# A change to a kernel

A Trainium2 kernel in raw Bass. Each change is traced through the code before it is run; then its result is given, and at the end why.

## The inputs

The reference program's inputs, by name, type and shape:

~~~text
L0_attn_x: float32 [2, 1024, 128]
L0_attn_qkv_w: float32 [384, 128]
L0_attn_qkv_b: float32 [384]
L0_attn_out_w: float32 [128, 128]
L0_attn_out_b: float32 [128]
L0_ffn_ln1_weight: float32 [128]
L0_ffn_ln1_bias: float32 [128]
L0_ffn_ln2_weight: float32 [128]
L0_ffn_ln2_bias: float32 [128]
L0_ffn_qkv_weight: float32 [256, 128]
L0_ffn_proj_weight: float32 [128, 128]
L0_ffn_router_weight: float32 [128, 8]
L0_ffn_moe_w1: float32 [8, 128, 512]
L0_ffn_moe_w2: float32 [8, 512, 128]
~~~

## The kernel

This version passes the check below. Parts that the changes do not touch are left out, as marked.

~~~python
from contextlib import ExitStack
import concourse.bass as bass
from concourse import mybir
F32 = mybir.dt.float32
BF16 = mybir.dt.bfloat16
U32 = mybir.dt.uint32
ALU = mybir.AluOpType
ACT = mybir.ActivationFunctionType
AX = mybir.AxisListType
P = 128
S = 2
N = 1024
D = 128
H = 16
DH = D // H
NB = N // P
NT = S * NB
# ... lines 18 to 24 left out
SCALE = float(DH) ** -0.5
# ... lines 26 to 29 left out
K_MAX = ROW_MAX
K_EXP = ROW_MAX + PARTS
SLOTS = 4
# ... lines 33 to 35 left out
V_BANK = (2, 7, 6, 0)
TURN_BANK = (4, 5, 3, 4)
W_BANK, LATE_BANK, LAST_BANK = 3, 1, 2
TC = 4
UNITS_C = H // 2
UNITS = NT // TC * UNITS_C
# ... lines 42 to 49 left out
SMALL = 3
EXPERTS = 8
TOP = 2
CAP = 640
CT = CAP // P
F = 512
FT = F // P
KV = 8
# ... lines 58 to 69 stand in the diff
 STATS2, ROOT2, X2, T2, LOGITS, LESS_MAX, EXP_LOGITS, ROUTE_A, ROUTE_B, RANK, SLOT, SCATTER0, SCATTER1, SCATTER2,
 SCATTER3, FOLD) = range(33)
STAGES = FOLD + 1
ENTRIES = (PROJECT, T1, QKV_MM, ATT_T, PROJECT2, T2, LOGITS, RANK, FOLD)
FIRST_AT = {RECIP_A: 3, RECIP_B: 4, TURN: 5, PROJECT: 6, HID: 6, STATS0: 6, ROOT0: 7, X1: 7, L1: 9, T1: 10, QKV_MM: 11,
# ... lines 75 to 154 left out
def body(nc, t):
    with ExitStack() as ctx:
        def sb(name, shape, dt=F32):
            return ctx.enter_context(nc.sbuf_tensor(name, shape, dt))
        def sem(name):
            return ctx.enter_context(nc.semaphore(name))
        ps = ctx.enter_context(nc.psum_tensor("ps", [P, 8, 512], F32))
        x_tok, ident = sb("x_tok", [P, NT, D]), sb("ident", [P, P])
# ... lines 163 to 170 left out
        before, ones = sb("before", [P, P], BF16), sb("ones", [P, P], BF16)
        expert_rank, expert_base = sb("expert_rank", [P, TC * EXPERTS]), sb("expert_base", [P, TC * EXPERTS])
        to_row = sb("to_row", [P, TOP, NT])
        zeros, blank = sb("zeros", [P, 8 * D]), sb("blank", [P, CT, XW])
# ... lines 175 to 186 left out
        slope_eye = sb("slope_eye", [P, H, P], BF16)
        v_unit = sb("v_unit", [P, SLOTS, NB, 4, 32])
# ... lines 189 to 194 left out
        qkv = sb("qkv", [P, NT, QKV])
        x_t = qkv[:, 0:8, :].rearrange("p a n -> p (a n)")
        proj = qkv[:, 8:12, :].rearrange("p (b a) n -> p b (a n)", b=2)
        rest = qkv[:, 12:16, :].rearrange("p (b a) n -> p b (a n)", b=2)
        got = qkv
# ... lines 200 to 205 stand in the diff
        l1 = sb("l1", [P, 2, TC, D])
        prod_mix = sb("prod_mix", [P, 2, TC, 2, D])
        prod, mix = prod_mix[:, 0], prod_mix[:, 1]
        less, weighed = (a.rearrange("p b t d -> p (b t d)")[:, 0:2 * D].rearrange("p (b d) -> p b d", b=2)
                         for a in (mix, prod))
        row_of = [sb(f"row_of{k}", [P, NT, XW]) for k in range(TOP)]
        stats = sb("stats", [P, 2, TC, 6])
        mv = [sb(f"mv{i}", [P, NT, 2]) for i in range(3)]
        last_stats = sb("last_stats", [P, NT, 6])
        var_eps = [sb(f"var_eps{i}", [P, NT]) for i in range(4)]
        rstd = [sb(f"rstd{i}", [P, NT]) for i in range(4)]
        shift, normed_var = sb("shift", [P, NT]), sb("normed_var", [P, NT])
# ... lines 218 to 225 left out
        top = [sb(f"top{k}", [P, TC]) for k in range(TOP)]
        hots = sb("hots", [P, TOP, TC * EXPERTS])
# ... lines 228 to 241 left out
        y_out = [prod_mix[:, u].rearrange("p b t d -> p (b t d)")[:, 0:CAP].rearrange("p (a d) -> p a d", a=CT)
                 for u in range(2)]
        columns = [sb(f"columns{u}", [P, CT, 2]) for u in range(2)]
        y_to = [sb(f"y_to{u}", [P, CT], U32) for u in range(2)]
        ld_w, ld_bias, ld_const, ld_slopes = sem("ld_w"), sem("ld_bias"), sem("ld_const"), sem("ld_slopes")
        ld_x = [sem(f"ld_x{g}") for g in range(NT // 4)]
        w_turned, w_kept = sem("w_turned"), sem("w_kept")
        x_turned, x_kept = sem("x_turned"), [sem(f"x_kept{g}") for g in range(NT // 4)]
# ... lines 250 to 268 left out
        small_loaded, expert_w_loaded, filled = sem("small_loaded"), sem("expert_w_loaded"), sem("filled")
# ... lines 270 to 284 left out
        scattered = sem("scattered")
        w_loaded = [sem(f"w_loaded{u}") for u in range(2)]
        x_loaded = [sem(f"x_loaded{u}") for u in range(2)]
        e_turned, e_kept = sem("e_turned"), sem("e_kept")
# ... lines 289 to 300 stand in the diff
            return SPANS[c][1]
        def tiles(c):
            return range(SPANS[c][0], SPANS[c][0] + width(c))
        def chunk(c):
# ... lines 305 to 328 left out
        def first_copies(y, e):
            c, half = piece(y)[1:]
            rows = slice(DH * head_of(0, e), DH * head_of(0, e) + DH)
            for i in range(PARTS):
                to = slice(PARTS * DH * i, PARTS * DH * (i + 1))
                if c == 0:
                    yield (q_stacks[to, 0, HALF * e:HALF * (e + 1)],
                           parts[rows, y, i, :].unsqueeze(1).broadcast_to([DH, PARTS, HALF]))
                else:
                    yield k_stacks[to, 0, e, HALF * half:HALF * (half + 1)], parts[rows, y, :, :]
        def fetch_group(eng, g):
# ... lines 340 to 345 stand in the diff
            body(0, 0)
            with eng.Fori(0, (E_ - 4) // 2) as turn:
                for u in (1, 2):
                    body(turn * 2 + u, u % 2)
            for e in range(E_ - 3, E_):
                body(e, e % 2)
        def has(e, ahead):
            return not isinstance(e, int) or e + ahead < E_
        @block.sync
        def _(sp):
            for g in range(NT // 4):
                s, blk = 4 * g // NB, 4 * g % NB
                sp.dma_start(x_tok[:, 4 * g:4 * g + 4, :], t["x"][s, blk * P:(blk + 4) * P, :].rearrange(
                    "(a p) d -> p a d", p=P)).then_inc(ld_x[g], 16)
                if g == 1:
                    with nc.allow_non_contiguous_dma(reason="one value per partition"):
                        for c in range(2):
                            sp.dma_start(bias_qk[:, c:c + 1], t["qkv_b"].rearrange("(h c d) -> c h d", c=3, d=DH)[c]
                                         .unsqueeze(2)).then_inc(ld_columns, 16)
            sp.dma_start(bias_all[:].rearrange("p h c d -> p (h c d)"),
                         t["qkv_b"].partition_broadcast(P)).then_inc(ld_bias, 16)
            def first_stack(y):
                sp.wait_ge(q3_ready, y + 1)
                for out, src in first_copies(y, 1):
                    sp.dma_start(out, src).then_inc(loaded_direct, 16)
# ... lines 371 to 419 left out
            def load_heads(c, first, last):
# ... lines 421 to 423 left out
                rows = slice(P // n * first, P // n * last)
# ... lines 425 to 436 left out
            for b in range(3):
                sp.wait_ge(parts_saved[b], SAVED[b])
# ... lines 439 to 441 left out
            for m in range(UNITS):
# ... lines 443 to 445 left out
                if m + 3 < UNITS:
                    if m > 0:
                        sp.wait_ge(ring_full, EXP_PLACE[m - 1, NB - 1, 1] + 1)
                    if m + 3 == UNITS_C:
                        sp.wait_ge(parts_saved[3], SAVED[3])
                    if m + 3 == 2 * UNITS_C:
                        sp.wait_ge(rest_saved, 16 * sum(1 if piece(y)[1] else PARTS for y in range(4, 8)))
# ... lines 453 to 461 left out
            def load_w(e, u):
                one = bass.ds(e, 1)
                sp.dma_start(w1[u][:], t["w1"][one].rearrange("o h f -> (o h) f")).then_inc(w_loaded[u], 16)
                sp.dma_start(w2[u][:], t["w2"][one].rearrange("o (a p) h -> p (o a) h", p=P)).then_inc(w_loaded[u], 16)
            def load_x(e, u):
                sp.dma_start(x_in[u], xd.rearrange("(e a p) w -> e p a w", a=CT, p=P)[bass.ds(e, 1)]
                             .rearrange("o p a w -> (o p) a w")).then_inc(x_loaded[u], 16)
            sp.wait_ge(scattered, 16 * TOP * NT)
            load_x(0, 0)
            load_x(1, 1)
            def body(e, u):
                if has(e, 2):
                    sp.wait_ge(e_kept, e + 1)
                    load_x(e + 2, u)
                    sp.wait_ge(y_full, e + 1)
# ... lines 477 to 485 stand in the diff
                    sp.wait_ge(normed_rest, g - 3)
                sp.dma_start(t["out"][lo // NB, lo % NB * P:(lo % NB + hi - lo) * P, :].rearrange("(a p) d -> p a d", p=P),
                             x_tok[:, lo:hi, :]).then_inc(written, 16)
            sp.wait_ge(written, 16 * len(LAST_GROUPS))
        @block.gpsimd
        def _(pool):
            pool.dma_start(distance[:], t["c_distance"]).then_inc(ld_const, 16)
            pool.dma_start(slope_eye[:, 0:4, :], t["c_slope_eye"][0:4].rearrange("h p n -> p h n")).then_inc(ld_const, 16)
# ... lines 494 to 498 left out
            pool.memset(v_unit[:, :, :, 0:2, :], 0.0).then_inc(v_zeros, 1)
# ... lines 500 to 502 left out
            for k in range(SLOTS):
                r = k % 2
                pool.memset(v_unit[:, k, :, 0:2, 16 + DH * r:16 + DH * (r + 1)], 1.0).then_inc(v_ones, 1)
# ... lines 506 to 556 left out
            def fetch(m):
# ... lines 558 to 561 left out
                if m == 4:
                    pool.wait_ge(late_row, 16)
                    pool.wait_ge(x_turned, NT // 4)
                    pool.tensor_tensor(x_tok[:], x_tok[:], out_b[:].unsqueeze(1).broadcast_to([P, NT, D]),
                                       ALU.add).then_inc(b_added, 1)
                if m == 0:
# ... lines 568 to 570 left out
                    pool.memset(zeros[:], 0.0).then_inc(late_set, 1)
                    pool.memset(blank[:], 0.0).then_inc(late_set, 1)
                    pool.wait_ge(late_set, 2)
                    pool.memset(blank[:, :, TO:TO + 1], float(TOP * NT * P)).then_inc(late_set, 1)
# ... lines 575 to 583 left out
                if m == 12:
                    pool.wait_ge(late_kept, 6)
                    pool.memset(mean_of[:], 1.0 / D).then_inc(fold_ready, 1)
                    pool.tensor_copy(ln1_rows[:], ln[:, 1:2].broadcast_to([D, P])).then_inc(fold_ready, 1)
                    pool.tensor_copy(ln2_rows[:], ln[:, 3:4].broadcast_to([D, P])).then_inc(fold_ready, 1)
                    pool.tensor_scalar(wq_fold, wq_t[:], ln[:, 0:1], None, ALU.mult).then_inc(fold_ready, 1)
                    pool.tensor_scalar(router_fold[:], router[:], ln[:, 2:3], None, ALU.mult).then_inc(fold_ready, 1)
# ... lines 591 to 601 left out
                if 4 <= m < 4 + EXPERTS:
                    e = m - 4
                    pool.dma_start(xd[e * CAP:(e + 1) * CAP, :].rearrange("(p a) w -> p (a w)", p=P),
                                   blank[:].rearrange("p a w -> p (a w)")).then_inc(filled, 16)
                i, rows = m - 4 - EXPERTS, 8 * P
# ... lines 607 to 612 stand in the diff
                    for k in range(SLOTS):
                        r = k % 2
                        pool.memset(v_unit[:, k, :, 2:4, 16 + DH * r:16 + DH * (r + 1)], 1.0).then_inc(v_ones, 1)
                    pool.wait_ge(v_ones, 2 * SLOTS)
                if m == UNITS_C:
                    pool.wait_ge(small_loaded, 16 * SMALL_DMAS)
                    for k in range(TOP):
                        pool.tensor_copy(row_of[k][:, :, TO], to_row[:, k, :]).then_inc(rows_ready, 1)
            def inverse_root(i, src, c):
# ... lines 622 to 624 left out
                pool.tensor_scalar(var_eps[i][:, chunk(c)], mv[src][:, chunk(c), 1], EPS, None,
                                   ALU.add).then_inc(var_raised[i], 1)
                pool.wait_ge(var_raised[i], c + 1)
                pool.tensor_tensor(rstd[i][:, chunk(c)], var_eps[i][:, chunk(c)], minus_half[:, 0:width(c)],
                                   ALU.pow).then_inc(rstd_ready[i], 1)
            def root_of_normed(c):
                mine = (slice(None), chunk(c))
                for k in range(2):
                    pool.wait_ge(rstd_ready[0] if k == 0 else unit_var, c + 1)
                    pool.tensor_tensor(normed_var[mine], mv[0][:, chunk(c), 1] if k == 0 else normed_var[mine],
                                       rstd[0][mine], ALU.mult).then_inc(unit_var if k == 0 else normed_var_ready, 1)
                pool.wait_ge(normed_var_ready, c + 1)
                pool.tensor_scalar(var_eps[1][mine], normed_var[mine], EPS, None, ALU.add).then_inc(var_raised[1], 1)
                pool.wait_ge(var_raised[1], c + 1)
                pool.tensor_tensor(rstd[1][mine], var_eps[1][mine], minus_half[:, 0:width(c)], ALU.pow).then_inc(rstd_ready[1], 1)
            def root_of_both(c):
                mine = (slice(None), chunk(c))
                pool.wait_ge(var_ready[0], c + 1)
                pool.tensor_scalar(var_eps[1][mine], mv[0][:, chunk(c), 1], 1.0 + EPS, EPS * EPS, ALU.mult,
                                   ALU.add).then_inc(var_raised[1], 1)
# ... lines 645 to 647 left out
            def late(stage, c):
                b = c % 2
                if stage == TURN and c < SMALL:
                    pool.wait_ge(den_inverse, inverses_by(c))
                    pool.tensor_tensor(turned[:, b, :].rearrange("p (q n) -> p q n", q=2), heads[:, b, :, 0, :],
                                       heads[:, b, :, 1, :], ALU.mult).then_inc(heads_kept, 1)
                if stage == HID and c < SMALL:
                    pool.wait_ge(ring_read, LATE_PLACE[PROJECT, c] + 1)
                    pool.tensor_tensor(hid[:, b].rearrange("p a d -> p (a d)"),
                                       rows_of(x_tok, c), moved[:, b, :],
                                       ALU.add).then_inc(hid_ready, 1)
# ... lines 659 to 664 left out
                if stage == X1 and c < SMALL:
                    pool.wait_ge(rstd_ready[0], c + 1)
                    for j, a in enumerate(tiles(c)):
                        last = pool.tensor_scalar(x_tok[:, a, :], hid[:, b, j, :], mv[0][:, a, 0:1], rstd[0][:, a:a + 1],
# ... lines 669 to 678 left out
                if stage == X2:
                    if c < PER_S:
                        pool.wait_ge(rstd_ready[2], c + 1)
                        for j, a in enumerate(tiles(c)):
                            last = pool.tensor_scalar(row_of[0][:, a, 0:D], hid[:, b, j, :], mv[1][:, a, 0:1],
                                                      rstd[2][:, a:a + 1], ALU.subtract, ALU.mult)
                        last.then_inc(x2_ready, 1)
                    pool.wait_ge(x2_ready, c + 1)
                    pool.tensor_copy(row_of[1][:, chunk(c), 0:D], row_of[0][:, chunk(c), 0:D]).then_inc(rows_ready, 1)
                    pool.wait_ge(hid2_ready, c + 1)
                    pool.tensor_tensor(rows_of(x_tok, c),
                                       rows_of(x_tok, c),
                                       hid[:, b, 0:width(c)].rearrange("p a d -> p (a d)"), ALU.add).then_inc(base_ready, 1)
                if SCATTER0 <= stage <= SCATTER3:
                    if stage == SCATTER0:
                        if c == 0:
                            pool.wait_ge(filled, 16 * FILLS)
                        pool.wait_ge(rows_ready, TOP + c + 1)
                        pool.wait_ge(slots_ready, c + 1)
                    first = (stage - SCATTER0) * SCATTERS
                    for i in range(first, first + SCATTERS):
                        k, j = i // width(c), i % width(c)
                        pool.indirect_dma_start(
                            out=xd, out_offset=bass.IndirectOffsetOnAxis(ap=slot_u[c][:, k, j:j + 1], axis=0),
                            in_=row_of[k][:, tiles(c)[j], :], in_offset=None, bounds_check=E_ * CAP - 1,
                            oob_is_err=False).then_inc(scattered, 16)
# ... lines 705 to 709 left out
            pool.dma_start(slope_eye[:, 4:H, :], t["c_slope_eye"][4:H].rearrange("h p n -> p h n")).then_inc(ld_slopes, 16)
# ... lines 711 to 722 left out
                    late(stage, c)
                if m + 2 < UNITS:
                    split_max(m + 2)
            for stage, c in TAIL:
# ... lines 727 to 735 stand in the diff
                        in_=y_out[u][:, a, :], in_offset=None, bounds_check=TOP * NT * P - 1,
                        oob_is_err=False).then_inc(y_sent[u], 16)
            for e in range(E_):
                body(e, e % 2)
        @block.tensor
        def _(pe):
            def turn_tokens(g):
                pe.wait_ge(ld_x[g], 16)
                for j in range(4):
                    mm = pe.transpose(ps[:, TURN_BANK[g], j * P:(j + 1) * P], x_tok[:, 4 * g + j, :], ident[:])
                mm.then_inc(x_turned, 1)
# ... lines 747 to 751 left out
            def project_v(g):
                for j in range(4):
                    tile = 4 * g + j
                    mm = pe.matmul(ps[:, V_BANK[g], j * P:(j + 1) * P], x_t[:, tile * P:(tile + 1) * P], w_t[:, 2, :],
                                   start=True, stop=True)
                mm.then_inc(v_ready, 1)
            pe.wait_ge(ld_w, 32)
            for a in range(3):
                mm = pe.transpose(ps[:, W_BANK, a * P:(a + 1) * P], w_nat[:, a, :], ident[:])
            mm.then_inc(w_turned, 1)
# ... lines 762 to 797 left out
            def scores(out, lhs, rhs, m, e, at):
                mm = pe.matmul(out, lhs, rhs, start=True, stop=at is None)
                if at is not None:
                    mm = pe.matmul(out[:, at:at + P], slope_eye[:, head_of(m, e), :], distance[:], start=False, stop=True)
                return mm
            def max_half(m, i, h):
# ... lines 804 to 807 left out
                mm = scores(max_pair(k)[:, h, :], q_stacks[0:K_MAX, m % SLOTS, P * i:P * (i + 1)],
# ... lines 809 to 834 left out
            def exp_half(m, j, e):
                n, per = N // heads_in(m), heads_in(m) // 2
                out, at = ring_bank(EXP_PLACE[m, j, e]), P * (j - first_block(m))
                for i in range(per):
                    mm = scores(out[:, n * i:n * (i + 1)], keys(m, per * e + i)[0:K_EXP, P * j:P * (j + 1)],
                                queries(m, per * e + i)[0:K_EXP], m, per * e + i, at if 0 <= at < n else None)
                mm.then_inc(ring_full, 1)
            def values(m, group, half):
                for j in range(GROUP * group, GROUP * (group + 1)):
# ... lines 844 to 851 left out
                    for c in range(4):
                        mm = pe.matmul(ps_o[32 * c:32 * c + 32, :], v_unit[:, m % SLOTS, j, c * heads_in(m) // 4, :],
# ... lines 854 to 857 left out
            def late(stage, c):
# ... lines 859 to 895 left out
                if stage == ATT_T:
                    if c < PER_S:
                        mm = pe.matmul(ring_bank(n), wv_t[:], turned[:, b, :], start=True, stop=True)
                    else:
                        pe.wait_ge(att_ready, c - PER_S + 1)
                        out = ring_bank(n)
                        for j in range(w):
                            mm = pe.transpose(out[:, j * P:(j + 1) * P], l1[:, b, j, :], ident[:])
                if stage == PROJECT2:
                    pe.wait_ge(ring_read, reads_by(LATE_PLACE[ATT_T, c]) + 1)
                    out = ring_bank(n)
                    for j in range(w):
                        mm = pe.matmul(out[:, j * P:(j + 1) * P], turned[:, b, j * P:(j + 1) * P], wp_t[:],
                                       start=True, stop=True)
                if stage == T2:
# ... lines 911 to 915 left out
                    for j, a in enumerate(tiles(c)):
                        mm = pe.transpose(out[:, j * P:(j + 1) * P],
                                          row_of[0][:, a, 0:D] if c < PER_S else hid[:, b, j, :], ident[:])
                if stage == LOGITS:
# ... lines 920 to 928 left out
                    for j in range(w):
                        mm = pe.matmul(out[:, j * EXPERTS:(j + 1) * EXPERTS], turned[:, b, j * P:(j + 1) * P],
                                       router[:] if c < PER_S else router_fold[:], start=True, stop=True)
                if stage == RANK:
                    pe.wait_ge(hot_ready, c + 1)
                    out = ring_bank(n)[:, 0:w * EXPERTS]
                    mm = pe.matmul(out, before[:], hot_any[:, chunk(c), :].rearrange("p a e -> p (a e)"),
                                   start=True, stop=False)
                    for j, a in enumerate(tiles(c)[:-1]):
                        mm = pe.matmul(out[:, (j + 1) * EXPERTS:], ones[:],
                                       hot_any[:, a, :].unsqueeze(1).broadcast_to([P, w - 1 - j, EXPERTS]),
                                       start=False, stop=(c == 0 and j == w - 2))
                    if c > 0:
                        pe.wait_ge(seen_ready, c)
                        mm = pe.matmul(out, ones[:], seen[:, c % 2].unsqueeze(1).broadcast_to([P, w, EXPERTS]),
# ... lines 944 to 989 left out
            def turn_x(e, u):
                pe.wait_ge(x_loaded[u], (e // 2 + 1) * 16 if isinstance(e, int) else (e - u) * 8 + 16)
                if not (isinstance(e, int) and e < 1):
                    pe.wait_ge(e_kept, e)
                for a in range(CT):
                    mm = pe.transpose(ps[:, a // 4, (a % 4) * P:(a % 4 + 1) * P], x_in[u][:, a, 0:D], ident[:])
                mm.then_inc(e_turned, 1)
            def up(e, u):
                pe.wait_ge(e_kept, e + 1)
                if not (isinstance(e, int) and e < 2):
                    pe.wait_ge(w_loaded[u], e // 2 * 32 if isinstance(e, int) else (e - u) * 16)
                for f in range(FT):
                    if not (isinstance(e, int) and e == 0 and f < 2):
                        pe.wait_ge(h_kept, e * FT + (f - 1))
                    for h in range(2):
                        mm = pe.matmul(ps[:, 2 + 2 * (f % 2) + h, 0:CAP // 2], w1[u][:, f * P:(f + 1) * P],
                                       x_in_t[u][:, h * CAP // 2:(h + 1) * CAP // 2], start=True, stop=True)
                    mm.then_inc(h_full, 1)
            def down(e, u):
                if not (isinstance(e, int) and e < 1):
                    pe.wait_ge(y_kept, e)
                for f in range(FT):
                    pe.wait_ge(h_kept, e * FT + (f + 1))
                    for a in range(CT):
                        mm = pe.matmul(ps[:, 6 + a // 4, (a % 4) * P:(a % 4 + 1) * P],
                                       act_t[u][:, f, a * P:(a + 1) * P], w2[u][:, f, :],
                                       start=(f == 0 and a % 4 == 0), stop=(f == FT - 1 and a in (3, CT - 1)))
                mm.then_inc(y_full, 1)
            pe.wait_ge(expert_w_loaded, 16 * WEIGHT_DMAS)
            pe.wait_ge(slots_ready, BANDS)
            turn_x(0, 0)
# ... lines 1021 to 1027 stand in the diff
                                       start=(f == 0), stop=(f == FT - 1))
                    mm.then_inc(tile_full, 1)
            def body(e, u):
                if has(e, 1):
                    turn_x(e + 1, 1 - u)
                if isinstance(e, int) and e == E_ - 1:
                    down_last(e, u)
                    return
                down(e, u)
# ... lines 1037 to 1042 stand in the diff
            act.dma_start(w_nat[:], t["qkv_w"].rearrange("(a p) d -> p a d", p=P)).then_inc(ld_w, 16)
            act.wait_ge(x_turned, 1)
            act.copy(x_t[:, 0:512], ps[:, TURN_BANK[0], :]).then_inc(x_kept[0], 1)
            def project(y):
                c, b = piece(y)[1], y % 2
# ... lines 1048 to 1051 left out
                act.activation(out, ps[:, PIECE_BANK[y], :], ACT.Identity,
                               bias=(bias_q_scaled[:, 0:1] if c == 0 else bias_qk[:, 1:2]),
                               scale=(SCALE if c == 0 else 1.0)).then_inc(qf_ready, 1)
# ... lines 1055 to 1058 left out
            def save(y):
                s, c, half = piece(y)
                cols = slice(half * 512, (half + 1) * 512)
                if c == 0:
                    for b, ready in enumerate((q1_ready, q2_ready, q3_ready)):
# ... lines 1064 to 1112 left out
            def late(stage, c):
                b, w = c % 2, width(c)
                if stage == L1 and c < SMALL:
                    act.wait_ge(x1_ready, c + 1)
                    act.wait_ge(rstd_ready[1], c + 1)
                    for j, a in enumerate(tiles(c)):
                        last = act.activation(l1[:, b, j, :], x_tok[:, a, :], ACT.Identity, scale=rstd[1][:, a:a + 1])
# ... lines 1120 to 1139 left out
                if stage == T1 and c < SMALL:
                    if c == 0:
                        act.wait_ge(small_loaded, 16 * SMALL_DMAS)
                    act.activation(turned[:, b, 0:w * P], bank, ACT.Identity, bias=ln[:, 1:2],
                                   scale=ln[:, 0:1]).then_inc(ring_read, 1)
# ... lines 1145 to 1157 left out
                if stage == T2 and c < PER_S:
                    act.activation(turned[:, b, 0:w * P], bank, ACT.Identity, bias=ln[:, 3:4],
                                   scale=ln[:, 2:3]).then_inc(ring_read, 1)
# ... lines 1161 to 1180 left out
            def body(e, u):
                for f in range(FT):
                    act.wait_ge(h_full, e * FT + (f + 1))
                    if not (isinstance(e, int) and e < 2) and f == 0:
                        act.wait_ge(y_full, e - 1)
                    act.activation(act_t[u][:, f, :].rearrange("p (h n) -> p h n", h=2),
                                   ps[:, 2 + 2 * (f % 2):4 + 2 * (f % 2), 0:CAP // 2],
                                   ACT.Gelu).then_inc(h_kept, 1)
            body(0, 0)
            body(1, 1)
            with act.Fori(0, (E_ - 2) // 2) as turn:
# ... lines 1192 to 1201 stand in the diff
                    act.wait_ge(last_var, g + 1)
                    act.activation(var_eps[3][:, lo:hi], mv[2][:, lo:hi, 1], ACT.Sqrt,
                                   bias=eps_column[:, 0:1]).then_inc(last_root, 1)
                if g > 0:
# ... lines 1206 to 1212 stand in the diff
        def _(dve):
            dve.wait_ge(w_turned, 1)
            for c in range(3):
                dve.tensor_copy(w_t[:, c, :].rearrange("p (h d) -> p h d", h=H),
                                ps[:, W_BANK, 0:3 * D].rearrange("p (h c d) -> p c h d", h=H, c=3)[:, c]
# ... lines 1218 to 1223 left out
            dve.tensor_scalar(bias_q_scaled[:], bias_qk[:, 0:1], SCALE, None, ALU.mult).then_inc(bq_ready, 1)
# ... lines 1225 to 1235 left out
            def keep_v(g):
                s, blk = g // 2, 4 * (g % 2)
                dve.wait_ge(v_ready, g + 1)
                for a in range(4):
                    last = dve.tensor_tensor(
# ... lines 1241 to 1243 left out
                last.then_inc(v_kept, 1)
# ... lines 1245 to 1264 left out
            def done(ins):
                n[0] += 1
                ins.then_inc(chain, 1)
                dve.wait_ge(chain, n[0])
            def norm_stats(i, src, c):
                for j in range(width(c)):
                    last = dve.bn_stats(stats[:, i, j, :], src[:, j, :])
                done(last)
                for j, a in enumerate(tiles(c)):
                    last = dve.bn_aggr(mv[i][:, a, :], stats[:, i, j, :])
# ... lines 1275 to 1299 left out
            def late(stage, c):
# ... lines 1301 to 1322 left out
                if stage == X1 and c >= SMALL:
                    dve.wait_ge(rstd_ready[0], c + 1)
                    for j, a in enumerate(tiles(c)):
                        last = dve.tensor_scalar(x_tok[:, a, :], hid[:, b, j, :], mv[0][:, a, 0:1], rstd[0][:, a:a + 1],
                                                 ALU.subtract, ALU.mult)
                    last.then_inc(x1_ready, 1)
                if stage == SCORE and c == PER_S:
                    dve.wait_ge(ring_read, reads_by(LATE_PLACE[QKV_MM, c]) + entries(QKV_MM, c))
                    for pos in range(2):
                        for r in range(2):
                            last = dve.tensor_tensor(query_head(prod[:, 0:w], pos, r), head_cols(c, 1, DH * r),
# ... lines 1334 to 1395 left out
                if stage == X2 and c >= PER_S:
                    dve.wait_ge(rstd_ready[2], c + 1)
                    for j, a in enumerate(tiles(c)):
                        last = dve.tensor_scalar(row_of[0][:, a, 0:D], hid[:, b, j, :], mv[1][:, a, 0:1],
# ... lines 1400 to 1449 left out
                if stage == SLOT:
# ... lines 1451 to 1464 left out
                    dve.tensor_scalar(slot_u[c][:], slot_f[:, :, 0:w], float(EXPERTS * CAP), None,
                                      ALU.add).then_inc(slots_ready, 1)
                    if c < LAST:
# ... lines 1468 to 1470 left out
                        else:
                            dve.tensor_tensor(seen[:, (c + 1) % 2], seen[:, c % 2], newly[:], ALU.add).then_inc(seen_ready, 1)
# ... lines 1473 to 1485 left out
            def keep_x(e, u):
                dve.wait_ge(e_turned, e + 1)
                if not (isinstance(e, int) and e < 2):
                    dve.wait_ge(h_full, e * FT - FT)
                    dve.wait_ge(y_kept, e - 1)
                dve.tensor_copy(columns[u][:], x_in[u][:, :, TO:XW])
                dve.tensor_scalar(x_in_t[u], ps[:, 0:2, :].rearrange("p a n -> p (a n)")[:, 0:CAP],
                                  ln[:, 2:3], ln[:, 3:4], ALU.mult, ALU.add).then_inc(e_kept, 1)
            def keep_y(e, u):
                dve.wait_ge(y_full, e + 1)
                if not (isinstance(e, int) and e < 2):
                    dve.wait_ge(y_sent[u], (e - u) * (16 * CT // 2))
                dve.wait_ge(e_kept, e + 1)
                dve.tensor_copy(y_to[u][:], columns[u][:, :, 0])
                for a in range(CT):
                    last = dve.tensor_scalar(y_out[u][:, a, :], ps[:, 6 + a // 4, (a % 4) * P:(a % 4 + 1) * P],
                                             columns[u][:, a, 1:2], None, ALU.mult)
                last.then_inc(y_kept, 1)
            keep_x(0, 0)
            keep_x(1, 1)
            keep_y(0, 0)
            keep_x(2, 0)
            keep_y(1, 1)
            keep_x(3, 1)
            with dve.Fori(0, (E_ - 4) // 2) as turn:
# ... lines 1511 to 1536 stand in the diff
                    last.then_inc(last_var, 1)
                if g > 0:
                    lo, hi = LAST_GROUPS[g - 1]
                    dve.wait_ge(last_root, g)
                    done(dve.reciprocal(rstd[3][:, lo:hi], var_eps[3][:, lo:hi]))
                    dve.scalar_tensor_tensor(out=shift[:, lo:hi], in0=mv[2][:, lo:hi, 0], scalar=-1.0,
                                             in1=rstd[3][:, lo:hi], op0=ALU.mult, op1=ALU.mult).then_inc(last_scale, 1)
# ... lines 1544 to 1550 stand in the diff
    def bf16_bits(a):
        return (np.asarray(a, np.float32).view(np.uint32) >> 16).astype(np.uint16)
    n = np.arange(N)
    lo, hi = n % P, n // P * P
    slope = 0.5 ** np.arange(H)
# ... lines 1556 to 1558 left out
    alibi_q = np.concatenate([mine, mine, mine * lo])
    alibi_k = slope[:, None, None] * np.concatenate([sign * (hi - P * np.arange(NB)[:, None]), sign * lo, -sign])[None]
    eye = np.eye(P)
    distance = -np.abs(np.arange(P)[:, None] - np.arange(P)[None, :])
    rows, cols = np.arange(P)[:, None], np.arange(P)[None, :]
    experts_ = np.arange(EXPERTS)
    return {
# ... lines 1566 to 1568 left out
        "c_minus": bf16_bits(-np.ones((PARTS, N))),
        "c_slope_eye": bf16_bits(slope[:, None, None] * eye[None]),
        "c_distance": bf16_bits(distance),
        "c_before": bf16_bits(rows < cols),
        "c_experts": np.stack([np.tile(EXPERTS - experts_, TC),
                               np.tile(CAP * experts_ - EXPERTS * CAP, TC)]).astype(np.float32),
        "c_to_row": (TOP * (P * np.arange(NT)[None, None, :] + np.arange(P)[:, None, None])
                     + np.arange(TOP)[None, :, None]).astype(np.float32),
    }
def program(nc, t):
    t["q_dram"] = nc.dram_tensor("q_dram", [S, H, PARTS, DH, N], BF16).ap()
    t["k_dram"] = nc.dram_tensor("k_dram", [S, H, DH, PARTS, N], BF16).ap()
    t["out_dram"] = nc.dram_tensor("out_dram", [PAIRS, 2 * DH, 8, QUARTER], F32).ap()
# ... lines 1582 to 1587 stand in the diff
    "L0_attn_out_b": "out_b", "L0_ffn_ln1_weight": "ln1_w", "L0_ffn_ln1_bias": "ln1_b",
    "L0_ffn_ln2_weight": "ln2_w", "L0_ffn_ln2_bias": "ln2_b", "L0_ffn_qkv_weight": "qkv_w2",
    "L0_ffn_proj_weight": "proj_w", "L0_ffn_router_weight": "router", "L0_ffn_moe_w1": "w1", "L0_ffn_moe_w2": "w2",
}
def kernel(**inputs):
# ... lines 1593 to 1598 left out
    for short, value in {**named, **constants()}.items():
        a = _np.ascontiguousarray(value)
        arrays[f"in_{short}"] = a
        ap = nc.dram_tensor(f"in_{short}", a.shape, mybir.dt.from_np(a.dtype), kind="ExternalInput").ap()
        t[short] = ap.bitcast(BF16) if a.dtype == _np.uint16 else ap
    t["out"] = nc.dram_tensor("out_0", [S, N, D], F32, kind="ExternalOutput").ap()
    program(nc, t)
    return _run(nc, [arrays], core_ids=[0]).results[0]["out_0"]
~~~

## The check

Each version is built for the chip and then run in the instruction-level simulator with its race detector on. The run must end, and the outputs must be finite and agree with the reference within bounds. A version can fail by a data race, a semaphore race, a deadlock, NaN or inf, wrong values, a read of memory that it has not written, or a refusal by the build. The simulator fills memory that was never written with NaN and refuses most reads of bytes that still belong to an earlier tile.

## Change 1, to the kernel above

~~~diff
--- before.py
+++ after.py
@@ -58,12 +58,14 @@
 QKV = 256
 EPS = 1e-5
 LAST_BANKS = (6, 7, 2, 3, 4)
+SUM_BANKS = (0, 1, 5, 6)
+WARM = 12
 XW = D + 2
 TO = D
 WEIGHT = D + 1
 SMALL_DMAS = 9
 WEIGHT_DMAS = 4
-FILLS = EXPERTS + TOP * NT // 8
+FILLS = EXPERTS + (TOP + 2) * NT // 8
 SCATTERS = 2
 LAST_GROUPS = ((0, 2), (2, 4), (4, 8), (8, 12), (12, 14), (14, 16))
 (RECIP_A, RECIP_B, TURN, PROJECT, HID, STATS0, ROOT0, X1, L1, T1, QKV_MM, SCORE, EXP2, MIX, ATT_T, PROJECT2, HID2,
@@ -200,6 +202,8 @@
         means = qkv[:, NT - 2:NT, :].rearrange("p a n -> p (a n)")[:, 0:QKV + EXPERTS]
         heads = sb("heads", [P, 2, 2, 2, QUARTER])
         proj_rest = heads[:].rearrange("p b q k n -> p (b q) (k n)")
+        got_two = (heads[:].rearrange("p b q k n -> p (b q k n)").rearrange("p (a d) -> p a d", a=NT),
+                   v_unit[:, 2:4, :, :, :].rearrange("p k n e d -> p (k n e d)").rearrange("p (a d) -> p a d", a=NT))
         turned = sb("turned", [P, 2, TC * P])
         moved = sb("moved", [P, 2, TC * P])
         hid = sb("hid", [P, 2, TC, D])
@@ -289,12 +293,15 @@
         h_full, h_kept = sem("h_full"), sem("h_kept")
         y_full, y_kept = sem("y_full"), sem("y_kept")
         tile_full, tile_kept = sem("tile_full"), sem("tile_kept")
-        y_sent = [sem(f"y_sent{u}") for u in range(2)]
+        y_sent, two_sent = [sem(f"y_sent{u}") for u in range(2)], [sem(f"two_sent{u}") for u in range(2)]
+        row_kept, rows_named, early_sums, summed = sem("row_kept"), sem("rows_named"), sem("early_sums"), sem("summed")
+        fetched_seventh = [sem(f"fetched_seventh{q}") for q in range(2)]
         fetched = [sem(f"fetched{g}") for g in range(len(LAST_GROUPS))]
-        sums_ready, last_var, last_root, last_scale = sem("sums_ready"), sem("last_var"), sem("last_root"), sem("last_scale")
+        fetched_last = [sem(f"fetched_last{g}") for g in range(len(LAST_GROUPS))]
+        last_var, last_root, last_scale = sem("last_var"), sem("last_root"), sem("last_scale")
         normed, normed_rest, written = sem("normed"), sem("normed_rest"), sem("written")
         q_dram, k_dram, out_dram, max_dram = t["q_dram"], t["k_dram"], t["out_dram"], t["max_dram"]
-        xd, yt = t["xd"], t["yt"]
+        xd, yt, y_two = t["xd"], t["yt"], t["y_two"]
         E_ = EXPERTS
         block = ctx.enter_context(nc.Block())
         def width(c):
@@ -340,6 +347,12 @@
             lo, hi = LAST_GROUPS[g]
             eng.dma_start(got[:, lo:hi, :], yt.rearrange("(a p k) d -> p a (k d)", p=P, k=TOP)[:, lo:hi, :]
                           ).then_inc(fetched[g], 16)
+        def fetch_last(eng, g):
+            lo, hi = LAST_GROUPS[g]
+            eng.dma_start(got_two[1][:, lo:hi, :], y_two[1].rearrange("(a p) d -> p a d", p=P)[:, lo:hi, :]
+                          ).then_inc(fetched_last[g], 16)
+        def sum_of(a):
+            return ps[:, SUM_BANKS[a // 4], (a % 4) * P:(a % 4 + 1) * P]
         def shared(g):
             return LAST_GROUPS[g][1] - LAST_GROUPS[g][0] < TC and g > 1
         def each_expert(eng, body):
@@ -477,9 +490,17 @@
                     load_w(e + 2, u)
             each_expert(sp, body)
             for u in range(2):
-                sp.wait_ge(y_sent[u], 16 * CT * E_ // 2)
+                sp.wait_ge(y_sent[u], 16 * CT * (E_ // 2 - 1))
+            for g in range(len(LAST_GROUPS)):
+                fetch_group(sp, g)
+            sp.wait_ge(two_sent[0], 16 * CT)
+            for q in range(2):
+                sp.dma_start(got_two[0][:, 8 * q:8 * q + 8, :],
+                             y_two[0].rearrange("(a p) d -> p a d", p=P)[:, 8 * q:8 * q + 8, :]
+                             ).then_inc(fetched_seventh[q], 16)
+            sp.wait_ge(two_sent[1], 16 * CT)
             for g in range(0, len(LAST_GROUPS), 2):
-                fetch_group(sp, g)
+                fetch_last(sp, g)
             for g, (lo, hi) in enumerate(LAST_GROUPS):
                 sp.wait_ge(normed, g + 1)
                 if shared(g):
@@ -607,6 +628,9 @@
                 if 0 <= i < TOP * NT * P // rows:
                     pool.dma_start(yt[i * rows:(i + 1) * rows, :].rearrange("(p a) d -> p (a d)", p=P),
                                    zeros[:]).then_inc(filled, 16)
+                if 0 <= i < 2 * NT * P // rows:
+                    pool.dma_start(y_two[i // 2].rearrange("(i p a) d -> i p (a d)", p=P, a=8)[i % 2],
+                                   zeros[:]).then_inc(filled, 16)
                 if m == UNITS_C + 1:
                     pool.memset(v_unit[:, :, :, 2:4, :], 0.0).then_inc(v_zeros, 1)
                     pool.wait_ge(v_zeros, 4)
@@ -727,9 +751,17 @@
                 late(stage, c)
             def body(e, u):
                 for a in range(CT):
-                    if e == E_ - 1:
-                        pool.wait_ge(tile_kept, a + 1)
-                    elif a == 0:
+                    if e >= E_ - 2:
+                        k = e - (E_ - 2)
+                        if a == 0:
+                            pool.wait_ge(rows_named, k + 1)
+                        pool.wait_ge(row_kept if k == 0 else tile_kept, a + 1)
+                        pool.indirect_dma_start(
+                            out=y_two[k], out_offset=bass.IndirectOffsetOnAxis(ap=y_to[u][:, a:a + 1], axis=0),
+                            in_=y_out[u][:, a, :], in_offset=None, bounds_check=NT * P - 1,
+                            oob_is_err=False).then_inc(two_sent[k], 16)
+                        continue
+                    if a == 0:
                         pool.wait_ge(y_kept, e + 1)
                     pool.indirect_dma_start(
                         out=yt, out_offset=bass.IndirectOffsetOnAxis(ap=y_to[u][:, a:a + 1], axis=0),
@@ -1021,7 +1053,7 @@
             up(0, 0)
             def down_last(e, u):
                 pe.wait_ge(h_kept, e * FT + FT)
-                pe.wait_ge(y_kept, e)
+                pe.wait_ge(row_kept, CT)
                 for a in range(CT):
                     for f in range(FT):
                         mm = pe.matmul(ps[:, LAST_BANKS[a], 0:P], act_t[u][:, f, a * P:(a + 1) * P], w2[u][:, f, :],
@@ -1037,6 +1069,25 @@
                 if has(e, 1):
                     up(e + 1, 1 - u)
             each_expert(pe, body)
+            for g, (lo, hi) in enumerate(LAST_GROUPS):
+                pe.wait_ge(early_sums, TOP * g + TOP)
+                if hi > 12:
+                    pe.wait_ge(tile_kept, 1)
+                for a in range(lo, hi):
+                    pe.matmul(sum_of(a), ident[:], x_tok[:, a, :], start=(a % 4 == 0), stop=False)
+            for q in range(2):
+                pe.wait_ge(fetched_seventh[q], 16)
+                for a in range(8 * q, 8 * q + 8):
+                    pe.matmul(sum_of(a), ident[:], got_two[0][:, a, :], start=False, stop=False)
+            pe.wait_ge(tile_kept, 2)
+            for i in range(WARM):
+                pe.matmul(ps[:, 7, :], ones[:], slope_eye[:, 0:4, :].rearrange("p h n -> p (h n)"),
+                          start=True, stop=True)
+            for g, (lo, hi) in enumerate(LAST_GROUPS):
+                pe.wait_ge(fetched_last[g], 16)
+                for a in range(lo, hi):
+                    mm = pe.matmul(sum_of(a), ident[:], got_two[1][:, a, :], start=False, stop=(a % 4 == 3))
+                mm.then_inc(summed, 1)
         @block.scalar
         def _(act):
             act.dma_start(ident[:], t["c_ident"]).then_inc(ld_w, 16)
@@ -1192,10 +1243,15 @@
                 for u in range(2):
                     body(turn * 2 + (2 + u), u)
             act.activation(root_of_eps[:], eps_column[:], ACT.Sqrt)
-            for u in range(2):
-                act.wait_ge(y_sent[u], 16 * CT * E_ // 2)
+            act.wait_ge(y_sent[1], 16 * CT * (E_ // 2 - 1))
+            act.wait_ge(e_kept, E_)
+            for a in range(CT):
+                act.wait_ge(tile_full, a + 1)
+                act.activation(y_out[1][:, a, :], ps[:, LAST_BANKS[a], 0:P], ACT.Identity,
+                               scale=columns[1][:, a, 1:2]).then_inc(tile_kept, 1)
+            act.wait_ge(two_sent[1], 16 * CT)
             for g in range(1, len(LAST_GROUPS), 2):
-                fetch_group(act, g)
+                fetch_last(act, g)
             for g in range(len(LAST_GROUPS) + 1):
                 if g < len(LAST_GROUPS):
                     lo, hi = LAST_GROUPS[g]
@@ -1206,7 +1262,7 @@
                     lo, hi = LAST_GROUPS[g - 1]
                     act.wait_ge(last_scale, g)
                     for a in range(lo, hi - shared(g - 1)):
-                        last = act.activation(x_tok[:, a, :], x_tok[:, a, :], ACT.Identity,
+                        last = act.activation(x_tok[:, a, :], sum_of(a), ACT.Identity,
                                               bias=shift[:, a:a + 1], scale=rstd[3][:, a:a + 1])
                     last.then_inc(normed, 1)
         @block.vector
@@ -1511,26 +1567,29 @@
                 for u in range(2):
                     keep_y(turn * 2 + (2 + u), u)
                     keep_x(turn * 2 + (4 + u), u)
-            keep_y(E_ - 2, 0)
-            e, u = E_ - 1, 1
-            dve.wait_ge(y_sent[u], (e - u) * (16 * CT // 2))
-            dve.wait_ge(e_kept, e + 1)
-            dve.tensor_copy(y_to[u][:], columns[u][:, :, 0])
-            for a in range(CT):
-                dve.wait_ge(tile_full, a + 1)
-                dve.tensor_scalar(y_out[u][:, a, :], ps[:, LAST_BANKS[a], 0:P], columns[u][:, a, 1:2], None,
-                                  ALU.mult).then_inc(tile_kept, 1)
+            for k, e in enumerate((E_ - 2, E_ - 1)):
+                dve.wait_ge(y_sent[k], 16 * CT * (E_ // 2 - 1))
+                dve.wait_ge(e_kept, e + 1)
+                done(dve.tensor_copy(y_to[k][:], columns[k][:, :, 0]))
+                dve.tensor_scalar(y_to[k][:], y_to[k][:], 1, None, ALU.logical_shift_right).then_inc(rows_named, 1)
+                if k == 0:
+                    dve.wait_ge(y_full, e + 1)
+                    for a in range(CT):
+                        dve.tensor_scalar(y_out[0][:, a, :], ps[:, 6 + a // 4, (a % 4) * P:(a % 4 + 1) * P],
+                                          columns[0][:, a, 1:2], None, ALU.mult).then_inc(row_kept, 1)
             dve.wait_ge(base_ready, BANDS)
+            for g, (lo, hi) in enumerate(LAST_GROUPS):
+                dve.wait_ge(fetched[g], 16)
+                for k in range(TOP):
+                    dve.tensor_tensor(x_tok[:, lo:hi, :], x_tok[:, lo:hi, :], got[:, lo:hi, k * D:(k + 1) * D],
+                                      ALU.add).then_inc(early_sums, 1)
+                    dve.wait_ge(early_sums, TOP * g + k + 1)
             for g in range(len(LAST_GROUPS) + 1):
                 if g < len(LAST_GROUPS):
                     lo, hi = LAST_GROUPS[g]
-                    dve.wait_ge(fetched[g], 16)
-                    for k in range(TOP):
-                        dve.tensor_tensor(x_tok[:, lo:hi, :], x_tok[:, lo:hi, :], got[:, lo:hi, k * D:(k + 1) * D],
-                                          ALU.add).then_inc(sums_ready, 1)
-                        dve.wait_ge(sums_ready, TOP * g + k + 1)
+                    dve.wait_ge(summed, g + 1)
                     for a in range(lo, hi):
-                        last = dve.bn_stats(last_stats[:, a, :], x_tok[:, a, :])
+                        last = dve.bn_stats(last_stats[:, a, :], sum_of(a))
                     done(last)
                     for a in range(lo, hi):
                         last = dve.bn_aggr(mv[2][:, a, :], last_stats[:, a, :])
@@ -1544,7 +1603,7 @@
                     if shared(g - 1):
                         dve.wait_ge(last_var, g)
                         a = hi - 1
-                        dve.tensor_scalar(x_tok[:, a, :], x_tok[:, a, :], mv[2][:, a, 0:1], rstd[3][:, a:a + 1],
+                        dve.tensor_scalar(x_tok[:, a, :], sum_of(a), mv[2][:, a, 0:1], rstd[3][:, a:a + 1],
                                           ALU.subtract, ALU.mult).then_inc(normed_rest, 1)
 def constants():
     import numpy as np
@@ -1582,6 +1641,7 @@
     t["max_dram"] = nc.dram_tensor("max_dram", [2, P, TURN_COLS], BF16).ap()
     t["xd"] = nc.dram_tensor("xd", [EXPERTS * CAP, XW], F32).ap()
     t["yt"] = nc.dram_tensor("yt", [TOP * NT * P, D], F32).ap()
+    t["y_two"] = [nc.dram_tensor(f"y_two{k}", [NT * P, D], F32).ap() for k in range(2)]
     body(nc, t)
 NAMES = {
     "L0_attn_x": "x", "L0_attn_qkv_w": "qkv_w", "L0_attn_qkv_b": "qkv_b", "L0_attn_out_w": "out_w",
~~~

### Trace

1. The hunks, in order.
- Constants: `SUM_BANKS = (0, 1, 5, 6)`, `WARM = 12`, `FILLS` from 8 + 4 = 12 to 8 + 8 = 16.
- `got_two`: views of `heads` and `v_unit[:, 2:4]` as [P, 16, 128].
- New semaphores `two_sent`, `row_kept`, `rows_named`, `early_sums`, `summed`, `fetched_seventh`, `fetched_last`; DRAM `y_two`.
- `fetch_last` loads `got_two[1]`; `sum_of(a)` is bank `SUM_BANKS[a // 4]`, 128 columns at `(a % 4) * P`.
- SP: waits `y_sent` at 16·5·3 = 240, issues all `fetch_group`, then the `got_two` loads.
- Pool: four more zero fills; experts 6 and 7 scatter into `y_two[k]`.
- PE: `down_last` waits `row_kept`; a tail of identity matmuls into `sum_of`, plus 12 matmuls into bank 7.
- ACT: evacuates `LAST_BANKS` into `y_out[1]`, three `fetch_last`, final activation reads `sum_of(a)`.
- DVE: shifted `y_to`, expert 6 evacuation, early sums, `bn_stats` and the shared `tensor_scalar` read `sum_of(a)`.
- `program` declares `y_two`, [2048, 128] each.

2. Fill count. With `rows = 8 * P` = 1024, `yt` takes 4096 / 1024 = 4 fills and `y_two` takes `2 * NT * P // rows` = 4, for i = 0..3: `y_two[0]` halves 0, 1, then `y_two[1]` halves 0, 1. With 8 `xd` fills the sum is 16 = `FILLS`. Pool waits `filled` ≥ 256 at `SCATTER0`, c = 0, long before the `y_two` scatters, so every row is zero first.

3. Shapes. `v_unit[:, 2:4]` holds 2·8·4·32 = 2048 elements = 16 × 128. `heads` holds 8·`QUARTER`; `QUARTER` is left out, and 256 gives 2048. No new SBUF tensor is added. Both loads follow `two_sent`, which follows `slots_ready` ≥ `BANDS` on PE through the expert chain; some of the attention readers of these buffers are left out.

4. `y_sent`. Experts 0..5 still scatter to `yt`: three per parity, 5 DMAs of 16 each, 240 per semaphore. SP, ACT and DVE wait for 240, the final value. `keep_y` runs for e = 0..5 and waits at most (5 − 1)·40 = 160. All are reachable.

5. `y_kept` now stops at 6. `down(6)` waits 6; `keep_x(7, 1)` waits `e - 1` = 6. The removed `pe.wait_ge(y_kept, e)` for 7 becomes `row_kept` ≥ 5, reached by the five `tensor_scalar` reads of banks 6 and 7. `down_last` writes banks 6, 7, 2, 3, 4 only after those reads complete.

6. Row indices. `c_to_row` is 2·token + k, so a shift right by 1 gives the token, below 2048. Blank rows hold 4096, shift to 2048, and exceed `bounds_check=NT * P - 1` = 2047 with `oob_is_err=False`. A token meets one expert once, so indices in `y_two[k]` are unique. `done(...)` orders the copy before the shift, and Pool waits `rows_named` ≥ k + 1. Whether the builder accepts the integer immediate of the shift on U32 is not shown; the Trainium skill (DVE: scalar operands, raw-bit mode) states logical shifts are exact in raw-bit mode.

7. ACT evacuation of expert 7. It writes `y_out[1]` after `y_sent[1]` ≥ 240, reads `columns[1]` after `e_kept` ≥ 8, and reads `LAST_BANKS[a]` after `tile_full` ≥ a + 1. Pool sends row a after `tile_kept` ≥ a + 1. Each tile has its own bank, so PE writing tile a + 1 meets no ACT read.

8. First PE pass over `sum_of`. Does it overwrite a bank still being read? Banks 0, 1 were last read in `keep_x(7, 1)`; PE passed `e_kept` ≥ 8 in `up(7, 1)`. Bank 5 (f odd: banks 4, 5) was last read by Gelu f = 3; `down_last` waited `h_kept` ≥ 32. Bank 6 is `LAST_BANKS[0]`; groups with `hi > 12` wait `tile_kept` ≥ 1. Bank 7 is `LAST_BANKS[1]`, and the warm matmuls wait `tile_kept` ≥ 2. `x_tok` is read after `early_sums` ≥ 2g + 2. These accesses are ordered.

9. Accumulation bits. a = 0 has `start=True` and clears bank 0's bits; a = 1, 2, 3 find them clear and overwrite; the second and third passes add. The same holds for a = 4, 8, 12. The sum is `x_tok` + `yt` rows (zero for experts 6, 7) + both `y_two` rows, which is the former sum.

10. Third PE pass against the readers. The writer is `mm = pe.matmul(sum_of(a), ident[:], got_two[1][:, a, :], start=False, stop=(a % 4 == 3))` with `mm.then_inc(summed, 1)` per group. The groups map to banks: g0 (0, 2) bank 0; g1 (2, 4) bank 0; g2 bank 1; g3 bank 5; g4 (12, 14) bank 6; g5 (14, 16) bank 6. After g0, `summed` = 1 and DVE passes `dve.wait_ge(summed, g + 1)` and runs `bn_stats(last_stats[:, a, :], sum_of(a))` for a = 0, 1 on bank 0, all 128 partitions. Does anything keep PE out of bank 0 meanwhile? For g1 PE waits only `fetched_last[1]` ≥ 16, a DMA that ACT issues after `two_sent[1]`, independent of DVE. PE then writes columns 256..511 of bank 0. No line makes PE wait on `last_var` or `chain`, and DVE does not wait for `summed` ≥ 2 before reading. The Trainium skill (PSUM — Partial Sum Buffer) states that two engines on one bank and quadrant collide even at disjoint columns. `fetched_last[0]` and `[1]` come from two queues released by the same wait, so the overlap is likely in time too. Further, the DVE read falls before the `stop=True` at a = 3, inside the open group of bank 0. The PE write and the DVE read of bank 0 are unordered; g4 and g5 repeat this on bank 6.

11. ACT against DVE. At trip g = 1 ACT waits `last_scale` ≥ 1 and reads `sum_of(0)`, `sum_of(1)`. DVE trip 1 ran `bn_stats` on a = 2, 3 with `done(last)` before incrementing `last_scale`, and `summed` ≥ 2 preceded that, so this pair is ordered. For shared groups, g4 and g5, `shared` is true: after `last_scale` = 5, ACT reads `sum_of(12)` while DVE, with only `dve.wait_ge(last_var, g)`, reads `sum_of(13)`. Both are bank 6, read against read, which the same page counts as a collision. For g5, a = 14 and 15 repeat it.

12. Hang check. `early_sums` needs `fetched[g]`, which need `y_sent` 240; `two_sent[1]` needs `tile_kept` 5 and `rows_named` 2; DVE gives `rows_named` 2 before the early sums. PE's tail follows `down_last`. No cycle appears.

13. Weighing. Counts, indices and values close. The first fault met is step 10: the g1 matmuls into bank 0 and the DVE `bn_stats` reads of bank 0 have no ordering on any schedule; steps 10 and 11 repeat it on bank 6. The columns are disjoint, so a detector that tracked bytes alone would let it through, and a refusal of the shift is a smaller possibility. The forecast is a PSUM bank conflict reported as a data race.

Verdict before the run: it fails with a data race (chance of passing: 17 in 100).

### Result

The version failed with a data race.

~~~text
PsumBankConflict: PSUM bank conflict (core 0): DVE READ(ps) and the earlier PE WRITE(ps) both use PSUM bank 0, partitions 0-31, and nothing orders them: the earlier instruction is PE instruction #3177 and engine DVE is only synchronized with PE instructions through #3176.
Prior Instruction I-5910 :  PE Matmult wait:S[fetched_last1]>=16 out=[dt.float32@ps_set+256:[[4096, 128], [1, 128]]] in=[dt.float32@v_unit_set+2304:[[4096, 128], [1, 128]], dt.float32@ident_set:[[128, 128], [1, 128]]] start_tensor_calc=False stop_tensor_calc=False tile_size=(128, 128) tile_position=(0, 0) 
Current Instruction I-8799 : DVE BNStats wait:S[summed]>=1 out=[dt.float32@last_stats_set:[[96, 128], [1, 6]]] in=[dt.float32@ps_set:[[4096, 128], [1, 128]]] 
~~~

## Trying a fix

Step 10 found it: I-5910 is a PE matmul of group 1 (`fetched_last1`, offset 256); I-8799 is DVE's `BNStats` of group 0, released at `summed` 1. Readers must wait for the bank's last group. Step 11's bank 6 reads need `normed` too.

~~~diff
--- before.py
+++ after.py
@@ -1588,5 +1588,5 @@
                 if g < len(LAST_GROUPS):
                     lo, hi = LAST_GROUPS[g]
-                    dve.wait_ge(summed, g + 1)
+                    dve.wait_ge(summed, g + 1 + (hi % TC > 0))
                     for a in range(lo, hi):
                         last = dve.bn_stats(last_stats[:, a, :], sum_of(a))
@@ -1603,4 +1603,5 @@
                     if shared(g - 1):
                         dve.wait_ge(last_var, g)
+                        dve.wait_ge(normed, g)
                         a = hi - 1
                         dve.tensor_scalar(x_tok[:, a, :], sum_of(a), mv[2][:, a, 0:1], rstd[3][:, a:a + 1],
~~~

The six `summed` waits become 2, 2, 3, 4, 6, 6, so no PE write to a bank is open when DVE reads it. `normed` 5 and 6 follow `last_scale` 5 and 6, issued before the new waits, so no cycle arises; `last_scale` 6 also follows DVE's read of tile 13. Left-out lines and faults hidden behind the first, in values or buffers, are the remaining risk. Chance of passing: 88 in 100.

The patched version passed the check.

The run confirms that the two added waits together pass; the patched version was not run on a chip. The `summed` wait cures the reported fault. No run tested the `normed` wait alone, so that the check would have refused two reads of bank 6 is not shown. Given up are DVE's statistics on groups 0 and 4 beside PE's matmuls of groups 1 and 5, and the overlap of DVE's shared tile with ACT's.

## Why change 1 failed

The rule is in the Trainium skill, PSUM — Partial Sum Buffer: two engines on one bank and quadrant collide even at disjoint columns, reads against reads included. Before the change the final sums stood in `x_tok` in SBUF, so the statistics and the normalisation touched no PSUM bank, and disjoint tiles were enough to keep the engines apart. On a chip an overlap in time would raise `PSUM_COLLISION` and could give wrong reads (not run).

The trace in hindsight. Steps 10 and 11 hold, and step 10 decided the result. The results settle two doubts: the build accepted the `logical_shift_right` of step 6, and the detector tracks banks, not bytes alone (step 13). Step 3 rested on left-out lines, `QUARTER` and some of the attention readers of `heads` and `v_unit`; the patched version passed with both buffers unchanged. The bank 6 conflicts were not reached in the first run, as the failure came first; the patched version orders both kinds.

To carry over. When a change moves sums into PSUM and releases readers group by group, map each group to its bank and check that no other engine reads a bank and quadrant while PE still writes a later group there, or while a second engine reads it. Disjoint columns do not separate accesses by two engines within one bank and quadrant.
